# A change to a kernel

A Trainium2 kernel in raw Bass for eight cores. Each change is traced through the code before it is run; then its result is given, and at the end why.

## The inputs

From the reference program:

~~~python
kernel_name = 'mk_dlrm_tower_d1_rec_r8_d5b4e5'
~~~

The reference program's inputs, by name, type and shape, before any split over the cores:

~~~text
dense_ctx: float32 [2048, 16]
ids: int32 [2048, 32]
tbl_0: float32 [1000, 32]
tbl_1: float32 [1000, 32]
tbl_2: float32 [1000, 32]
tbl_3: float32 [125000, 32]
tbl_4: float32 [1000, 32]
tbl_5: float32 [125000, 32]
tbl_6: float32 [1000, 32]
tbl_7: float32 [12500, 32]
tbl_8: float32 [1000, 32]
tbl_9: float32 [125000, 32]
tbl_10: float32 [12500, 32]
tbl_11: float32 [12500, 32]
tbl_12: float32 [125000, 32]
tbl_13: float32 [1000, 32]
tbl_14: float32 [12500, 32]
tbl_15: float32 [125000, 32]
tbl_16: float32 [125000, 32]
tbl_17: float32 [12500, 32]
tbl_18: float32 [1250, 32]
tbl_19: float32 [125000, 32]
tbl_20: float32 [1250, 32]
tbl_21: float32 [12500, 32]
tbl_22: float32 [12500, 32]
tbl_23: float32 [1000, 32]
tbl_24: float32 [1250, 32]
tbl_25: float32 [1250, 32]
tbl_26: float32 [1000, 32]
tbl_27: float32 [1250, 32]
tbl_28: float32 [1000, 32]
tbl_29: float32 [1000, 32]
tbl_30: float32 [1250, 32]
tbl_31: float32 [1000, 32]
W_top1: float32 [145, 512]
b_top1: float32 [512]
W_top2: float32 [512, 256]
b_top2: float32 [256]
W_top3: float32 [256, 1]
L0_rec_W0: float32 [128, 1024]
L0_rec_b0: float32 [128]
L0_rec_W1: float32 [128, 2048]
L0_rec_b1: float32 [128]
L0_rec_W2: float32 [1, 2048]
L0_rec_b2: float32 [1]
~~~

## The kernel

This version passes the check below. Parts that the changes do not touch are left out, as marked.

~~~python
import numpy as np
import concourse.bass as bass
from concourse import mybir
from contextlib import ExitStack
F32 = mybir.dt.float32
F32R = mybir.dt.float32r
I32 = mybir.dt.int32
ALU = mybir.AluOpType
ACT = mybir.ActivationFunctionType
AX = mybir.AxisListType
CORES = 8
B, F, D = 2048 // CORES, 32, 32
O = 128
H = O // 2
DENSE, HID1, HID2 = 16, 512, 256
T = 512
SB = T // D
NQ = B // SB
QUAD = 4
NK = NQ // QUAD
REP = 128 // F
ROT_PAIRS = F // REP // 2
GATHERS = SB * F // 128
SHIFT_S, SHIFT_HALF = 4, F // 2
SHIFT0 = [t % 4 + SHIFT_HALF * (t // 4) for t in range(2 * ROT_PAIRS)]
ROT = 2 * ROT_PAIRS
W0_TILES, W1_TILES, W2_TILES = 4, 16, QUAD
W1_SPLIT = W1_TILES // 2 + 2
AHEAD = 2
STREAM = [("L1", 0, 0), ("L1", 0, 1), ("L1", 1, 0), ("L1", 1, 1), ("L0", 0, 0), ("L1", 2, 0), ("L1", 2, 1), ("L0", 1, 0),
          ("L1", 3, 0), ("L1", 3, 1)]
def forms_of(entry):
    kind, u, half = entry
    return "split" if kind == "L1" and half == 1 and u >= 1 else "whole"
P_RING, PART_RING = 8, 4
X_RING, XG_RING, XQ_RING, XREP_RING, DIRECT_RING = 3, 4, 3, 2, 3
LOW_BACK = 2
AT_Z0, AT_Z1 = 3, 6
AT_H1LO, AT_DIRECT = 7, 7
AT_V = 7
AT_X_MAIN = 9
Z2_PRODUCT, Z2_SUM, Z2_OUT = (1, 3), (1, 5), (1, 6)
WARM_UP = 10
TOP_LOAD_STEP = 2
XS_AT = {0: [3], 1: [6], 3: [8], 4: [9], 5: [10, 11], 6: [12], 7: [13], 8: [14], 9: [15]}
XS_LATE = {0: [4, 5], 1: [7]}
XQ_AT = {1: [0, 1, 2, 3, 4, 5], 2: [6, 7], 4: [8], 5: [9], 6: [10, 11], 7: [12], 8: [13], 9: [14], 10: [15]}
def gather_after(q, g):
    if q < QUAD:
        return None if q < 3 else 1 + g // 2
    n = (q - QUAD) * GATHERS + g
    return 2 + 7 * n // 8 if q < 2 * QUAD else 20 + 2 * (n - QUAD * GATHERS)
TO_HID1, TO_HID2, TO_Y = [(13, 9), (14, 1), (14, 2), (14, 3)], (15, 3), (15, 5)
HID1_OUT, HID2_OUT, Y_OUT = {(14, 3): (0, 1), (14, 7): (2, 3)}, (15, 6), (15, 7)
MLP_BLOCKS = [(0, 3 * QUAD * SB), (3 * QUAD * SB, B)]
LAST_B = MLP_BLOCKS[-1][1] - MLP_BLOCKS[-1][0]
class Slot:
    def __init__(self, entry, step, at):
        (self.kind, self.u, self.half), maker = entry
        self.split = maker == "split"
        self.step, self.at = step, at
        self.q = step + AHEAD if self.kind == "L0" else step
def all_slots():
    layer0, layer1 = ([k for k in STREAM if k[0] == kind] for kind in ("L0", "L1"))
    slots = [Slot((e, forms_of(e)), step, i) for step in range(-AHEAD, 0) for i, e in enumerate(layer0)]
    for q in range(NQ):
        stream = STREAM if q + AHEAD < NQ else layer1
        slots += [Slot((e, forms_of(e)), q, at) for at, e in enumerate(stream)]
    part = 0
    for n, x in enumerate(slots):
        x.n = n + 1
        part += x.split
        x.part = part
    return slots
SLOTS = all_slots()
STEPS = {q: [x for x in SLOTS if x.step == q] for q in range(-AHEAD, NQ)}
PARTS = [x for x in SLOTS if x.split]
FIRST_L1 = next(x.n for x in SLOTS if x.kind == "L1")
def slot_of(kind, q, u, half=0):
    return next(x for x in SLOTS if (x.kind, x.q, x.u, x.half) == (kind, q, u, half))
def last_of(kind, q):
    return [x for x in SLOTS if (x.kind, x.q) == (kind, q)][-1]
def windows(xs, q, first, rows):
    return bass.AP(tensor=xs.tensor, offset=xs.offset + (2 * F * q + first) * T,
                   ap=[[T, F], [SHIFT_S * T, REP], [1, rows * T]])
def scratch_rows(xs, q, n):
    return bass.AP(tensor=xs.tensor, offset=xs.offset + 2 * F * q * T + GATHERS * D * n,
                   ap=[[T, F], [F * T, 2], [1, GATHERS * D]])
def px_unit(q):
    return q if q < QUAD else QUAD - 1 + q // QUAD
def last_chunk(unit):
    return unit if unit < QUAD else QUAD * (unit - QUAD + 2) - 1
PX_AT = {(0, 6): 2, (1, 6): 3, **{(QUAD * k - AHEAD, 8): QUAD - 1 + k for k in range(1, NK)}}
def build(nc, table, ids, dense_ctx, w0_d, w0x_d, w1_d, w2_d, bias_d, ones_d,
          W_top1, b_top1, W_top2, b_top2, W_top3, out):
    ctx = ExitStack()
    with ctx:
        def sb(name, shape, dt=F32):
            return ctx.enter_context(nc.sbuf_tensor(name, shape, dt))
        def ps(name, shape):
            return ctx.enter_context(nc.psum_tensor(name, shape, F32))
        def sem(name):
            return ctx.enter_context(nc.semaphore(name))
        xs = nc.dram_tensor("x_scratch", (NQ, 2 * F, T), F32).ap()
        ids_t = sb("ids_t", [128, NQ * GATHERS + 1], I32)
        idx, base = ids_t[:, 0:NQ * GATHERS], ids_t[:, NQ * GATHERS:NQ * GATHERS + 1]
        XG = sb("XG", [128, XG_RING, GATHERS * D])
        XQ, XQrot = sb("XQ", [128, XQ_RING, T]), sb("XQrot", [128, T])
        xrep = sb("xrep", [128, XREP_RING, T])
        xrot = sb("xrot", [128, X_RING, ROT, T])
        hT_rows = sb("hT_rows", [128, T])
        hT = hT_rows[0:H, :]
        hrep = sb("hrep", [128, 2, 2, T])
        P = sb("P", [128, P_RING, 2, T])
        Phi, Plo = sb("Phi", [128, PART_RING, 2, T], F32R), sb("Plo", [128, PART_RING, 2, T], F32R)
        PX = sb("PX", [128, T])
# ... lines 117 to 121 left out
        ones = sb("ones", [128, QUAD])
        z2m = sb("z2m", [128, NK, QUAD, SB // REP, REP])
        feat = sb("feat", [128, B])
        w0x = sb("w0x", [128, 2, 4, 128])
        w0x_sum, w0x_low = sb("w0x_sum", [128, 4, 128]), sb("w0x_low", [128, 2, 128])
        W0xhi, W0xmix = sb("W0xhi", [128, 4, 128], F32R), sb("W0xmix", [128, 2, 128], F32R)
        W0f, W1f = sb("W0f", [128, W0_TILES, 128]), sb("W1f", [128, W1_TILES, 128])
# ... lines 129 to 131 left out
        bias = sb("bias", [128, 3])
# ... lines 133 to 139 left out
        ones_row, y_last = sb("ones_row", [1, LAST_B]), sb("y_last", [LAST_B, 1])
        bt2_row, wt3_row = (w0x[0:n, r, 0:2, :].rearrange("p q n -> p (q n)") for r, n in ((0, 1), (1, LAST_B)))
        y, hid2_last = xrep[0:1, 0, 0:MLP_BLOCKS[0][1]], xrep[0:LAST_B, 1, 0:HID2]
        w0a, w0b = (hid1[:, 2 * n:2 * n + 2, :].rearrange("p k n -> p (k n)").rearrange("p (t n) -> p t n", n=128)
                    for n in range(2))
        w2 = hid2[:, :, :].rearrange("p k n -> p (k n)").rearrange("p (t n) -> p t n", n=128)
        pz0, pz1, pV = ps("pz0", [128, 2, T]), ps("pz1", [128, 2, T]), ps("pV", [128, 2, T])
        pM = ps("pM", [128, 2, T])
        idx_loaded, idx_ready = sem("idx_loaded"), sem("idx_ready")
        w0_loaded, w0x_loaded, w2_loaded, bias_loaded = (sem("w0_loaded"), sem("w0x_loaded"), sem("w2_loaded"),
                                                         sem("bias_loaded"))
        top_loaded, w1f_loaded = sem("top_loaded"), sem("w1f_loaded")
        w2f_loaded = sem("w2f_loaded")
        w0_sum, w_hi, w_low_rows, w_lo, z2m_zero = (sem("w0_sum"), sem("w_hi"), sem("w_low_rows"), sem("w_lo"),
                                                    sem("z2m_zero"))
        xg_gathered = [sem(f"xg_gathered{r}") for r in range(XG_RING)]
        xs_written = [sem(f"xs_written{r}") for r in range(XG_RING)]
        xq_loaded = [sem(f"xq_loaded{r}") for r in range(XQ_RING)]
        xqrot_loaded = sem("xqrot_loaded")
        xrep_loaded = [sem(f"xrep_loaded{r}") for r in range(XREP_RING)]
        early_loaded = [sem(f"early_loaded{r}") for r in range(X_RING)]
        across_loaded = [sem(f"across_loaded{q}") for q in range(AHEAD)]
        late_loaded = [sem(f"late_loaded{r}") for r in range(X_RING)]
        h_made = sem("h_made")
        h_loaded = [sem(f"h_loaded{r}") for r in range(2)]
        made = sem("made")
        hi_ready, lo_ready, main_done = sem("hi_ready"), sem("lo_ready"), sem("main_done")
        px_made, pxhi_ready, pxlo_ready = sem("px_made"), sem("pxhi_ready"), sem("pxlo_ready")
# ... lines 168 to 175 left out
        TOP_LOADS = 10
        def gathered(q):
            return xg_gathered[q % XG_RING], 16 * GATHERS * (q // XG_RING + 1)
        def written(q):
            return xs_written[q % XG_RING], 16 * REP * (q // XG_RING + 1)
        def write_scratch(engine, q, parts):
            engine.wait_ge(*gathered(q))
            for n in parts:
                engine.dma_start(scratch_rows(xs, q, n), XG[F * n:F * n + F, q % XG_RING, :].unsqueeze(1)
                                 .broadcast_to([F, 2, GATHERS * D])).then_inc(xs_written[q % XG_RING], 16)
        def turn(q, ring):
            return 16 * (q // ring + 1)
        def hid1_psum(blk, m):
            first, end = MLP_BLOCKS[blk]
            n = end - first
            if blk == 0:
                return pM[:, m // 2, n * (m % 2):n * (m % 2) + n]
            return pM[:, m, 0:n] if m < 2 else pz0[:, m % 2, 0:n]
        block = ctx.enter_context(nc.Block())
        @block.sync
        def _(sp):
            def load_xrep(q):
                if q >= XREP_RING:
                    sp.wait_ge(made, last_of("L0", q - XREP_RING).n)
                    if q - XREP_RING < QUAD:
                        sp.wait_ge(px_made, q - XREP_RING + 1)
                sp.wait_ge(*written(q))
                sp.dma_start(xrep[:, q % XREP_RING, :], xs[q, 0:F, :].unsqueeze(1).broadcast_to([F, REP, T])
                             ).then_inc(xrep_loaded[q % XREP_RING], 16)
            def load_early(q):
                if q >= X_RING:
                    sp.wait_ge(made, slot_of("L1", q - X_RING, 1, 1).n)
                sp.wait_ge(*written(q))
                sp.dma_start(xrot[:, q % X_RING, 0:ROT // 2, :].rearrange("p r t -> p (r t)"),
                             windows(xs, q, SHIFT0[0], ROT // 2)).then_inc(early_loaded[q % X_RING], 16)
            def load_across(q):
                sp.wait_ge(*written(q))
                sp.dma_start(xrot[:, q % X_RING, ROT // 2, :], windows(xs, q, SHIFT0[ROT // 2], 1)).then_inc(across_loaded[q], 16)
            def load_late(q):
                if q >= X_RING:
                    sp.wait_ge(made, last_of("L1", q - X_RING).n)
                    if q - X_RING < QUAD:
                        sp.wait_ge(px_made, q - X_RING + 1)
                sp.wait_ge(*written(q))
                first = ROT // 2 + (q < AHEAD)
                sp.dma_start(xrot[:, q % X_RING, first:ROT, :].rearrange("p r t -> p (r t)"),
                             windows(xs, q, SHIFT0[first], ROT - first)).then_inc(late_loaded[q % X_RING], 16)
            def load_xq(q):
                k, c = divmod(q, QUAD)
                rows = slice(F * c, F * c + F)
                if k >= XQ_RING:
                    sp.wait_ge(q_done, k - XQ_RING + 1)
                sp.wait_ge(*written(q))
                sp.dma_start(XQ[rows, k % XQ_RING, :], xs[q, 0:F, :]).then_inc(xq_loaded[k % XQ_RING], 16)
                if k >= 1:
                    if k >= 2:
                        sp.wait_ge(px_made, QUAD + k - 1)
                    sp.dma_start(XQrot[rows, :], xs[q, F // 2:F // 2 + F, :]).then_inc(xqrot_loaded, 16)
            def load_top(n):
                to, of = [(wt1[:, :], W_top1[0:128, :]),
                          (wtz[:, :], W_top1[128:129, :].broadcast_to([128, HID1])),
                          (wtd, W_top1[129:129 + DENSE, :]),
                          (denseT, dense_ctx),
                          (wt2[:, :, :], W_top2.rearrange("(k p) n -> p k n", p=128)),
                          (wt3[:, :, :], W_top3.rearrange("(k p) n -> p k n", p=128)),
                          (bt1[:, :], b_top1.rearrange("(m p) -> p m", p=128)),
                          (bt2[:, :], b_top2.rearrange("(m p) -> p m", p=128)),
                          (bt2_row, b_top2.rearrange("(o n) -> o n", o=1)),
                          (wt3_row, W_top3.rearrange("n o -> o n").broadcast_to([LAST_B, HID2]))][n]
                sp.dma_start(to, of, allow_slow_non_contiguous=True).then_inc(top_loaded, 16)
            sp.dma_start(ids_t[:, :], ids).then_inc(idx_loaded, 16)
            write_scratch(sp, 0, range(REP // 2))
            for q in range(AHEAD):
                load_xrep(q)
                load_early(q)
                load_across(q)
            load_late(0)
            write_scratch(sp, 2, range(REP))
            load_late(1)
            load_xrep(2)
            load_early(2)
            load_late(2)
            for q in range(NQ):
                for c in XS_AT.get(q, []):
                    write_scratch(sp, c, range(REP))
                for c in XQ_AT.get(q, []):
                    load_xq(c)
                if q + X_RING < NQ:
# ... lines 264 to 269 left out
                if 0 <= q - TOP_LOAD_STEP < TOP_LOADS:
                    load_top(q - TOP_LOAD_STEP)
            sp.wait_ge(y_copied, 1)
            sp.dma_start(out[0:MLP_BLOCKS[0][1], :].rearrange("n o -> o n"), y).then_inc(stored, 16)
            sp.wait_ge(y_ready, 1)
            sp.dma_start(out[MLP_BLOCKS[1][0]:B, :], y_last[:, :]).then_inc(stored, 16)
            sp.wait_ge(stored, 16 * len(MLP_BLOCKS))
        @block.gpsimd
        def _(pool):
            def gather(q, g):
                if q >= XG_RING and g == 0:
                    pool.wait_ge(*written(q - XG_RING))
                after = gather_after(q, g)
                if after is not None:
                    pool.wait_ge(made, after)
                n = q * GATHERS + g
                nc.gpsimd.indirect_dma_start(XG[:, q % XG_RING, D * g:D * g + D], None, table,
                                             bass.IndirectOffsetOnAxis(ap=idx[:, n:n + 1], axis=0)
                                             ).then_inc(xg_gathered[q % XG_RING], 16)
            pool.wait_ge(idx_ready, 1)
            for q in range(NQ):
                for g in range(GATHERS):
                    gather(q, g)
        @block.vector
        def _(dve):
            def product(x):
                ring = x.n - 1
                if ring >= P_RING:
                    before = SLOTS[ring - P_RING]
                    if before.split:
                        dve.wait_ge(lo_ready, before.part)
                    else:
                        dve.wait_ge(main_done, before.n)
                pair = xrot[:, x.q % X_RING, 2 * x.u:2 * x.u + 2, :]
                if 2 * x.u < ROT // 2:
                    dve.wait_ge(early_loaded[x.q % X_RING], turn(x.q, X_RING))
                else:
                    dve.wait_ge(late_loaded[x.q % X_RING], turn(x.q, X_RING))
                    if x.q < AHEAD:
                        dve.wait_ge(across_loaded[x.q], 16)
                if x.kind == "L1":
                    dve.wait_ge(h_loaded[x.q % 2], 32 * (x.q // 2 + 1))
                    other = hrep[:, x.q % 2, x.half, :]
                else:
                    dve.wait_ge(xrep_loaded[x.q % XREP_RING], turn(x.q, XREP_RING))
                    other = xrep[:, x.q % XREP_RING, :]
                nc.vector.tensor_tensor(P[:, ring % P_RING, :, :], pair,
                                        other.unsqueeze(1).broadcast_to([128, 2, T]), ALU.mult).then_inc(made, 1)
            def low_part(x):
                if not x.split:
                    return
                dve.wait_ge(hi_ready, x.part)
                whole = P[:, (x.n - 1) % P_RING, :, :]
                r = (x.part - 1) % PART_RING
                nc.vector.tensor_tensor(Plo[:, r, :, :], whole, Phi[:, r, :, :].bitcast(F32),
                                        ALU.subtract).then_inc(lo_ready, 1)
            def px_product(unit):
                if unit >= 1:
                    dve.wait_ge(pxlo_ready, unit)
                if unit < QUAD:
                    if unit < AHEAD:
                        dve.wait_ge(across_loaded[unit], 16)
                    else:
                        dve.wait_ge(late_loaded[unit % X_RING], turn(unit, X_RING))
                    dve.wait_ge(xrep_loaded[unit % XREP_RING], turn(unit, XREP_RING))
                    one, other = xrep[:, unit % XREP_RING, :], xrot[:, unit % X_RING, ROT // 2, :]
                else:
                    k = unit - QUAD + 1
                    dve.wait_ge(xqrot_loaded, 16 * QUAD * k)
                    dve.wait_ge(xq_loaded[k % XQ_RING], QUAD * turn(k, XQ_RING))
                    one, other = XQ[:, k % XQ_RING, :], XQrot[:, :]
                nc.vector.tensor_tensor(PX[:, :], one, other, ALU.mult).then_inc(px_made, 1)
            def px_low(unit):
                dve.wait_ge(pxhi_ready, unit + 1)
                nc.vector.tensor_tensor(PXlo[:, unit % 2, :], PX[:, :], PXhi[:, unit % 2, :].bitcast(F32),
                                        ALU.subtract).then_inc(pxlo_ready, 1)
            def h1_low(q):
                dve.wait_ge(h1_ready, q + 1)
                nc.vector.tensor_tensor(h1[H:128, :], h1f, h1[0:H, :].bitcast(F32),
                                        ALU.subtract).then_inc(h1lo_ready, 1)
            def direct_sum(q):
                dve.wait_ge(z0_read, q + 1)
                dve.wait_ge(z1_read, q + 1)
                nc.vector.tensor_reduce(feat[:, SB * q:SB * q + SB],
                                        direct[:, q % DIRECT_RING, :].rearrange("p (b d) -> p b d", d=D),
                                        AX.X, ALU.add).then_inc(direct_used, 1)
            def z2_product(k):
                if k >= 1:
                    dve.wait_ge(z2_sum, k)
                dve.wait_ge(v_done, QUAD * (k + 1))
                dve.wait_ge(xq_loaded[k % XQ_RING], QUAD * turn(k, XQ_RING))
                nc.vector.tensor_tensor(Qp[:, :], pV[:, k % 2, :], XQ[:, k % XQ_RING, :], ALU.mult).then_inc(q_done, 1)
            dve.wait_ge(idx_loaded, 16)
            nc.vector.tensor_tensor(idx, idx, base.broadcast_to([128, NQ * GATHERS]), ALU.add).then_inc(idx_ready, 1)
            dve.wait_ge(w0_loaded, 16)
            nc.vector.tensor_tensor(W0f[:, :, :], w0a, w0b, ALU.add).then_inc(w0_sum, 1)
            dve.wait_ge(w0x_loaded, 16)
            nc.vector.tensor_tensor(w0x_sum[:, :, :], w0x[:, 0, :, :], w0x[:, 1, :, :], ALU.add).then_inc(w0_sum, 1)
            nc.vector.memset(ones_row[:, :], 1.0)
            nc.vector.memset(z2m[:, :, :, :, :], 0.0).then_inc(z2m_zero, 1)
            dve.wait_ge(w_hi, 1)
            nc.vector.tensor_tensor(w0x_low[:, :, :], w0x_sum[:, 0:2, :], W0xhi[:, 0:2, :].bitcast(F32),
                                    ALU.subtract).then_inc(w_low_rows, 1)
            dve.wait_ge(w_low_rows, 1)
            nc.vector.tensor_tensor(W0xmix[:, :, :], w0x_low[:, :, :], W0xhi[:, 2:4, :].bitcast(F32),
                                    ALU.add).then_inc(w_lo, 1)
            for step in range(-AHEAD, 0):
                for x in STEPS[step]:
                    product(x)
                px_product(step + AHEAD)
                px_low(step + AHEAD)
            dve.wait_ge(w_hi, 2)
            dve.wait_ge(w1f_loaded, 16)
            nc.vector.tensor_tensor(W1lo[:, :, :], W1f[:, W1_SPLIT:W1_TILES, :], W1hi[:, :, :].bitcast(F32),
                                    ALU.subtract).then_inc(w_lo, 1)
            dve.wait_ge(w_hi, 3)
            dve.wait_ge(w2_loaded, 16)
            nc.vector.tensor_tensor(W2lo[:, :, :], w2, W2hi[:, :, :].bitcast(F32), ALU.subtract).then_inc(w_lo, 1)
            order = [x for q in range(NQ) for x in STEPS[q]]
            behind = [None] * LOW_BACK + order
# ... lines 390 to 416 left out
        def _(act):
            def high_part(x):
                if not x.split:
                    return
                if x.part > PART_RING:
                    act.wait_ge(main_done, PARTS[x.part - 1 - PART_RING].n)
                act.wait_ge(made, x.n)
                whole = P[:, (x.n - 1) % P_RING, :, :]
                nc.scalar.copy(Phi[:, (x.part - 1) % PART_RING, :, :], whole).then_inc(hi_ready, 1)
            def px_high(unit):
                act.wait_ge(px_made, unit + 1)
                if unit >= 2:
                    act.wait_ge(z0_done, last_chunk(unit - 2) + 1)
                nc.scalar.copy(PXhi[:, unit % 2, :], PX[:, :]).then_inc(pxhi_ready, 1)
            def z0_out(q):
                act.wait_ge(z0_done, q + 1)
                if q >= 1:
                    act.wait_ge(h_loaded[(q - 1) % 2], 32 * ((q + 1) // 2))
                nc.scalar.activation(hT, pz0[0:H, q % 2, :], ACT.Relu,
                                     bias=b0t[0:H, :]).then_inc(h_made, 1)
                if q >= DIRECT_RING:
                    act.wait_ge(direct_used, q - DIRECT_RING + 1)
                nc.scalar.activation(direct[0:H, q % DIRECT_RING, :], pz0[H:128, q % 2, :], ACT.Relu,
                                     bias=b0t[H:128, :]).then_inc(z0_read, 1)
            def spread_h(q):
                act.wait_ge(h_made, q + 1)
                if q >= 2:
                    act.wait_ge(made, last_of("L1", q - 2).n)
                for half in range(2):
                    act.dma_start(hrep[:, q % 2, half, :], hT[F * half:F * half + F, :].unsqueeze(1)
                                  .broadcast_to([F, REP, T])).then_inc(h_loaded[q % 2], 16)
            def z1_out(q):
                act.wait_ge(main_done, last_of("L1", q).n)
                z = pz1[:, q % 2, :]
                if q >= 1:
                    act.wait_ge(v_done, q)
                if q + 1 < NQ:
                    nc.scalar.activation(h1[0:H, :], z[0:H, :], ACT.Relu, bias=b1t[0:H, :])
                nc.scalar.activation(h1f, z[0:H, :], ACT.Relu, bias=b1t[0:H, :]).then_inc(h1_ready, 1)
                nc.scalar.activation(direct[H:128, q % DIRECT_RING, :], z[H:128, :], ACT.Relu,
                                     bias=b1t[H:128, :]).then_inc(z1_read, 1)
            def z2_out(k):
                act.wait_ge(z2_sum, k + 1)
                if k == 0:
                    act.wait_ge(z2m_zero, 1)
                for b in range(REP):
                    rows = slice(D * b, D * b + D)
                    sums = pV[rows, k % 2, 0:SB // REP * QUAD].rearrange("p (n c) -> p c n", c=QUAD)
                    nc.scalar.activation(z2m[rows, k, :, :, b], sums, ACT.Relu, bias=b2t[rows, :]).then_inc(z2_ready, 1)
            act.dma_start(hid1[:, :, :].rearrange("p k n -> p (k n)"), w0_d).then_inc(w0_loaded, 16)
            act.dma_start(w0x[:, :, :, :].rearrange("p k t n -> p (k t n)"), w0x_d).then_inc(w0x_loaded, 16)
            act.dma_start(bias[:, :], bias_d).then_inc(bias_loaded, 16)
            act.dma_start(W1f[:, :, :], w1_d).then_inc(w1f_loaded, 16)
            act.dma_start(w2, w2_d).then_inc(w2_loaded, 16)
            act.dma_start(W2f[:, :], w2_d[0:H, W2_TILES - 1, :]).then_inc(w2f_loaded, 16)
            act.dma_start(ones[:, :], ones_d).then_inc(ones_loaded, 16)
            act.wait_ge(w0_sum, 2)
            nc.scalar.copy(W0xhi[:, :, :], w0x_sum[:, :, :]).then_inc(w_hi, 1)
            write_scratch(act, 0, range(REP // 2, REP))
            write_scratch(act, 1, range(REP))
            act.wait_ge(w1f_loaded, 16)
            nc.scalar.copy(W1hi[:, :, :], W1f[:, W1_SPLIT:W1_TILES, :]).then_inc(w_hi, 1)
            act.wait_ge(w2_loaded, 16)
            nc.scalar.copy(W2hi[:, :, :], w2).then_inc(w_hi, 1)
            act.wait_ge(bias_loaded, 16)
            for q in range(AHEAD):
                px_high(q)
                z0_out(q)
                spread_h(q)
            def hid1_out(blk, parts=range(HID1 // 128)):
                first, end = MLP_BLOCKS[blk]
                for m in parts:
                    act.wait_ge(hid1_done, 4 * blk + (2 * (m // 2) + 2 if blk == 0 else m + 1))
                    nc.scalar.activation(hid1[:, m, first:end], hid1_psum(blk, m), ACT.Relu,
                                         bias=bt1[:, m:m + 1]).then_inc(hid1_act, 1)
            def hid2_out():
                first, end = MLP_BLOCKS[0]
                for m in range(HID2 // 128):
                    act.wait_ge(hid2_done, m + 1)
                    nc.scalar.activation(hid2[:, m, first:end], pM[:, m, 0:end - first], ACT.Relu,
                                         bias=bt2[:, m:m + 1]).then_inc(hid2_act, 1)
            def y_out():
                act.wait_ge(y_done, 1)
                nc.scalar.copy(y, pM[0:1, 0, 0:MLP_BLOCKS[0][1]]).then_inc(y_copied, 1)
            for q in range(NQ):
                for x in STEPS[q]:
                    high_part(x)
                    if (q, x.at) in PX_AT:
                        px_high(PX_AT[q, x.at])
                    if 1 <= q < NQ - 1 and x.at == AT_Z0:
                        z0_out(q + 1)
                        spread_h(q + 1)
                    if q >= 1 and x.at == AT_Z1:
                        z1_out(q - 1)
                    if q >= QUAD and (q % QUAD, x.at) == Z2_OUT:
                        z2_out(q // QUAD - 1)
# ... lines 513 to 523 left out
        def _(pe):
            def main(x):
                if x.kind == "L0":
                    acc, full_w = pz0[:, x.q % 2, :], W0f[:, 2 * x.u:2 * x.u + 2, :]
                    opens, closes = x.u == 0, False
                    if opens and x.q >= 2:
                        pe.wait_ge(z0_read, x.q - 1)
                else:
                    first = W1_TILES // 2 * x.half + 2 * x.u
                    acc, full_w = pz1[:, x.q % 2, :], W1f[:, first:first + 2, :]
                    split = slice(first - W1_SPLIT, first - W1_SPLIT + 2)
                    opens, closes = (x.u, x.half) == (0, 0), x is last_of("L1", x.q)
                    if opens and x.q >= 2:
                        pe.wait_ge(z1_read, x.q - 1)
                    if x.n == FIRST_L1:
                        pe.wait_ge(w1f_loaded, 16)
                if x.split:
                    r = (x.part - 1) % PART_RING
                    if x.part == 1:
                        pe.wait_ge(w_lo, 2)
                    hi_w, lo_w = W1hi[:, split, :], W1lo[:, split, :]
                    pe.wait_ge(hi_ready, x.part)
                    for t in range(2):
                        nc.tensor.matmul(acc, lo_w[:, t, :], Phi[:, r, t, :], start=opens and t == 0, stop=False)
                        nc.tensor.matmul(acc, hi_w[:, t, :], Phi[:, r, t, :], start=False, stop=False)
                    pe.wait_ge(lo_ready, x.part)
                    for t in range(2):
                        last = nc.tensor.matmul(acc, hi_w[:, t, :], Plo[:, r, t, :], start=False,
                                                stop=closes and t == 1)
                else:
                    pe.wait_ge(made, x.n)
                    for t in range(2):
                        last = nc.tensor.matmul(acc, full_w[:, t, :], P[:, (x.n - 1) % P_RING, t, :],
                                                start=opens and t == 0, stop=closes and t == 1)
                last.then_inc(main_done, 1)
            def x_main(q):
                pe.wait_ge(pxlo_ready, px_unit(q) + 1)
                acc, r = pz0[:, q % 2, :], px_unit(q) % 2
                rows, n = (slice(0, 128), 0) if q < QUAD else (slice(F * (q % QUAD), F * (q % QUAD) + F), 1)
                nc.tensor.matmul(acc, W0xmix[rows, n, :], PXhi[rows, r, :], start=False, stop=False)
                nc.tensor.matmul(acc, W0xhi[rows, n, :], PXlo[rows, r, :], start=False, stop=True).then_inc(z0_done, 1)
# ... lines 565 to 577 left out
            def layer2_sum(k):
                if k == 0:
                    pe.wait_ge(ones_loaded, 16)
                pe.wait_ge(q_done, k + 1)
                for n in range(SB // REP):
                    last = nc.tensor.matmul(pV[:, k % 2, QUAD * n:QUAD * n + QUAD], Qp[:, 128 * n:128 * n + 128],
                                            ones[:, :], start=True, stop=True)
                last.then_inc(z2_sum, 1)
# ... lines 586 to 589 left out
                def dense(m):
                    nc.tensor.matmul(hid1_psum(blk, m), wtd[:, 128 * m:128 * m + 128], denseT[:, first:end],
                                     start=True, stop=False)
                def features(m):
                    nc.tensor.matmul(hid1_psum(blk, m), wt1[:, 128 * m:128 * m + 128], feat[:, first:end],
                                     start=False, stop=False)
                def layer2_sums(m):
                    nc.tensor.matmul(hid1_psum(blk, m), wtz[:, 128 * m:128 * m + 128], z2,
                                     start=False, stop=True).then_inc(hid1_done, 1)
# ... lines 599 to 622 left out
            def to_hid2():
                first, end = MLP_BLOCKS[0]
                for k in range(HID1 // 128):
                    pe.wait_ge(hid1_act, 4)
                    for m in range(HID2 // 128):
                        last = nc.tensor.matmul(pM[:, m, 0:end - first], wt2[:, k, 128 * m:128 * m + 128],
                                                hid1[:, k, first:end], start=k == 0, stop=k == 3)
                        if k == 3:
                            last.then_inc(hid2_done, 1)
            def to_y():
                first, end = MLP_BLOCKS[0]
                pe.wait_ge(hid2_act, 2)
                for k in range(HID2 // 128):
                    last = nc.tensor.matmul(pM[0:1, 0, 0:end - first], wt3[:, k, :], hid2[:, k, first:end],
                                            start=k == 0, stop=k == 1)
                last.then_inc(y_done, 1)
            def last_to_hid2():
                first, end = MLP_BLOCKS[1]
                sums = pz1[0:end - first, 0, 0:HID2]
                for k in range(HID1 // 128):
                    pe.wait_ge(hid1_act, 4 + k + 1)
                    last = nc.tensor.matmul(sums, hid1[:, k, first:end], wt2[:, k, :], start=False, stop=k == 3)
                last.then_inc(hid2_done, 1)
            pe.wait_ge(w0_sum, 1)
            for n in range(WARM_UP):
                nc.tensor.matmul(pz1[:, 0, :], W0f[:, 0, :], W0f[:, :, :].rearrange("p t n -> p (t n)"),
                                 start=True, stop=True)
            for step in range(-AHEAD, 0):
                for x in STEPS[step]:
                    main(x)
                if step == -AHEAD:
                    pe.wait_ge(w_lo, 1)
                x_main(step + AHEAD)
            for q in range(NQ):
                for x in STEPS[q]:
                    main(x)
                    if q + AHEAD < NQ and x.at == AT_X_MAIN:
                        x_main(q + AHEAD)
                    if q >= 1 and x.at == AT_V:
                        if q == 1:
                            pe.wait_ge(w_lo, 3)
                        layer2(q - 1)
                    if q >= QUAD and (q % QUAD, x.at) == Z2_SUM:
                        layer2_sum(q // QUAD - 1)
# ... lines 667 to 674 left out
def rotations():
    i, s = np.divmod(np.arange(128), REP)
    return (i[:, None] + np.array(SHIFT0)[None, :] + SHIFT_S * s[:, None]) % F
def laid_out(inputs):
# ... lines 679 to 687 left out
    w0x = np.zeros((2, 4, 128, O), W0.dtype)
    for term, rows in enumerate((pair[:F // 2], pair[F // 2:])):
        for half in range(2):
            w0x[term, 2 * half, 128 // 2 * half:128 // 2 * (half + 1):REP] = rows
            for c in range(QUAD):
                w0x[term, 2 * half + 1, F * c + F // 2 * half:F * c + F // 2 * (half + 1)] = rows
    w1 = np.concatenate([W1[:, i + F * half, m].transpose(1, 2, 0) for half in range(2)], axis=1)
    w2 = np.zeros((128, W2_TILES, 128), W2.dtype)
    for c in range(QUAD):
        w2[:, c, F * c:F * c + F] = np.concatenate([W2, W2])
    tables = [np.asarray(inputs[f"tbl_{n}"]) for n in range(F)]
    first_row = np.cumsum([0] + [t.shape[0] for t in tables[:-1]])
    shared = {"table": np.concatenate(tables), "w1": w1, "w2": w2,
              "w0": np.concatenate([w0a, w0b], axis=1).reshape(128, -1), "w0x": w0x.transpose(2, 0, 1, 3).reshape(128, -1),
              "ones": np.kron(np.eye(QUAD, dtype=np.float32), np.ones((F, 1), np.float32)),
              "bias": np.stack([np.broadcast_to(np.asarray(inputs["L0_rec_b" + n]), 128) for n in "012"], axis=1)}
    for name in ("W_top1", "b_top1", "W_top2", "b_top2", "W_top3"):
        shared[name] = np.asarray(inputs[name])
    shared = {name: np.ascontiguousarray(a) for name, a in shared.items()}
    ids = np.asarray(inputs["ids"]).reshape(CORES, B, F)
    ids = ids.reshape(CORES, NQ, REP, GATHERS, F).transpose(0, 2, 4, 1, 3).reshape(CORES, 128, -1)
    base = np.broadcast_to(np.tile(first_row, REP).astype(ids.dtype)[:, None], (CORES, 128, 1))
    ids = np.concatenate([ids, base], axis=2)
    dense = np.asarray(inputs["dense_ctx"]).reshape(CORES, B, DENSE).transpose(0, 2, 1)
    own = [{"ids": np.ascontiguousarray(ids[c]), "dense": np.ascontiguousarray(dense[c])} for c in range(CORES)]
    return shared, own
def kernel(**inputs):
    import concourse.bacc as bacc
    from concourse.bass_utils import run_bass_kernel_spmd
    shared, own = laid_out(inputs)
    nc = bacc.Bacc("TRN2", target_bir_lowering=False, num_devices=CORES)
    d = {name: nc.dram_tensor("in_" + name, a.shape, mybir.dt.from_np(a.dtype), kind="ExternalInput").ap()
         for name, a in {**shared, **own[0]}.items()}
    out = nc.dram_tensor("y_out", (B, 1), F32, kind="ExternalOutput").ap()
    build(nc, d["table"], d["ids"], d["dense"], d["w0"], d["w0x"], d["w1"], d["w2"], d["bias"], d["ones"],
          d["W_top1"], d["b_top1"], d["W_top2"], d["b_top2"], d["W_top3"], out)
    maps = [{"in_" + name: a for name, a in {**shared, **mine}.items()} for mine in own]
    r = run_bass_kernel_spmd(nc, maps, core_ids=list(range(CORES)))
    return np.concatenate([core["y_out"] for core in r.results])
~~~

## The check

Each version is built for the chip and then run in the instruction-level simulator with its race detector on. The run must end, and the outputs must be finite and agree with the reference within bounds. A version can fail by a data race, a semaphore race, a deadlock, NaN or inf, wrong values, a read of memory that it has not written, or a refusal by the build. The simulator fills memory that was never written with NaN and refuses most reads of bytes that still belong to an earlier tile. The race detector takes semaphore waits and drains, with what follows from them, as order. Queue order serves between TensorE's matmuls and transposes, except in the row-tile case below; on another engine it does not order a compute instruction's write after an earlier compute instruction's read, whatever the distance. It also counts as data races, when nothing orders them, two engines on one PSUM bank and 32-partition quadrant, reads included; two matmuls from different row tiles of one tiling mode into one bank and quadrant; and two Pool instructions in which different Q7 cores both read or both write the same 16 partitions, the cores being counted from each operand's start partition. A wait on an engine's compute instruction covers its earlier compute instructions. Most reads of SBUF or PSUM bytes last written under another tensor's name are refused, padding included.

## Change 1, to the kernel above

~~~diff
--- before.py
+++ after.py
@@ -27,10 +27,13 @@
 W0_TILES, W1_TILES, W2_TILES = 4, 16, QUAD
 W1_SPLIT = W1_TILES // 2 + 2
 AHEAD = 2
-STREAM = [("L1", 0, 0), ("L1", 0, 1), ("L1", 1, 0), ("L1", 1, 1), ("L0", 0, 0), ("L1", 2, 0), ("L1", 2, 1), ("L0", 1, 0),
-          ("L1", 3, 0), ("L1", 3, 1)]
+PICKS = 2 + ROT // 2
+LAYER1 = [("L1", u, half, 0) for u in range(ROT_PAIRS) for half in range(2)]
+STREAM = LAYER1[0:4] + [("L0", 0, 0, 2)] + LAYER1[4:6] + [("L0", 1, 0, 2)] + LAYER1[6:8]
+FIRST_STREAM = (LAYER1[0:4] + [("L0", 0, 0, 1), ("L0", 1, 0, 1)] + LAYER1[4:6] + [("L0", 0, 0, 2)] + LAYER1[6:8]
+                + [("L0", 1, 0, 2)])
 def forms_of(entry):
-    kind, u, half = entry
+    kind, u, half, _ = entry
     return "split" if kind == "L1" and half == 1 and u >= 1 else "whole"
 P_RING, PART_RING = 8, 4
 X_RING, XG_RING, XQ_RING, XREP_RING, DIRECT_RING = 3, 4, 3, 2, 3
@@ -38,7 +41,8 @@
 AT_Z0, AT_Z1 = 3, 6
 AT_H1LO, AT_DIRECT = 7, 7
 AT_V = 7
-AT_X_MAIN = 9
+AT_X_MAIN = {**{(q, 9): q + AHEAD for q in range(1, NQ - AHEAD)}, (0, 6): 1, (0, 11): 2}
+AT_FIRST_Z0 = 7
 Z2_PRODUCT, Z2_SUM, Z2_OUT = (1, 3), (1, 5), (1, 6)
 WARM_UP = 10
 TOP_LOAD_STEP = 2
@@ -56,16 +60,15 @@
 LAST_B = MLP_BLOCKS[-1][1] - MLP_BLOCKS[-1][0]
 class Slot:
     def __init__(self, entry, step, at):
-        (self.kind, self.u, self.half), maker = entry
-        self.split = maker == "split"
+        self.kind, self.u, self.half, ahead = entry
+        self.split = forms_of(entry) == "split"
         self.step, self.at = step, at
-        self.q = step + AHEAD if self.kind == "L0" else step
+        self.q = step + ahead
 def all_slots():
-    layer0, layer1 = ([k for k in STREAM if k[0] == kind] for kind in ("L0", "L1"))
-    slots = [Slot((e, forms_of(e)), step, i) for step in range(-AHEAD, 0) for i, e in enumerate(layer0)]
+    slots = [Slot(e, -1, u) for u, e in enumerate([("L0", 0, 0, 1), ("L0", 1, 0, 1)])]
     for q in range(NQ):
-        stream = STREAM if q + AHEAD < NQ else layer1
-        slots += [Slot((e, forms_of(e)), q, at) for at, e in enumerate(stream)]
+        stream = FIRST_STREAM if q == 0 else STREAM if q + AHEAD < NQ else LAYER1
+        slots += [Slot(e, q, at) for at, e in enumerate(stream)]
     part = 0
     for n, x in enumerate(slots):
         x.n = n + 1
@@ -73,7 +76,7 @@
         x.part = part
     return slots
 SLOTS = all_slots()
-STEPS = {q: [x for x in SLOTS if x.step == q] for q in range(-AHEAD, NQ)}
+STEPS = {q: [x for x in SLOTS if x.step == q] for q in range(-1, NQ)}
 PARTS = [x for x in SLOTS if x.split]
 FIRST_L1 = next(x.n for x in SLOTS if x.kind == "L1")
 def slot_of(kind, q, u, half=0):
@@ -90,8 +93,8 @@
     return q if q < QUAD else QUAD - 1 + q // QUAD
 def last_chunk(unit):
     return unit if unit < QUAD else QUAD * (unit - QUAD + 2) - 1
-PX_AT = {(0, 6): 2, (1, 6): 3, **{(QUAD * k - AHEAD, 8): QUAD - 1 + k for k in range(1, NK)}}
-def build(nc, table, ids, dense_ctx, w0_d, w0x_d, w1_d, w2_d, bias_d, ones_d,
+PX_AT = {(0, 5): 1, (0, 10): 2, (1, 6): 3, **{(QUAD * k - AHEAD, 8): QUAD - 1 + k for k in range(1, NK)}}
+def build(nc, table, ids, dense_ctx, w0_d, w0x_d, w1_d, w2_d, bias_d, ones_d, pick_d,
           W_top1, b_top1, W_top2, b_top2, W_top3, out):
     ctx = ExitStack()
     with ctx:
@@ -143,13 +146,17 @@
         w0a, w0b = (hid1[:, 2 * n:2 * n + 2, :].rearrange("p k n -> p (k n)").rearrange("p (t n) -> p t n", n=128)
                     for n in range(2))
         w2 = hid2[:, :, :].rearrange("p k n -> p (k n)").rearrange("p (t n) -> p t n", n=128)
+        pick = P[:, P_RING - 1, :, :].rearrange("p t n -> p (t n)").rearrange("p (k n) -> p k n", n=128)
         pz0, pz1, pV = ps("pz0", [128, 2, T]), ps("pz1", [128, 2, T]), ps("pV", [128, 2, T])
         pM = ps("pM", [128, 2, T])
+        first_xrep = pM[:, 1, :]
+        first_xrot = [pz1[:, 0, :], pz1[:, 1, :], pV[:, 0, :], pV[:, 1, :], pM[:, 0, :]]
         idx_loaded, idx_ready = sem("idx_loaded"), sem("idx_ready")
         w0_loaded, w0x_loaded, w2_loaded, bias_loaded = (sem("w0_loaded"), sem("w0x_loaded"), sem("w2_loaded"),
                                                          sem("bias_loaded"))
         top_loaded, w1f_loaded = sem("top_loaded"), sem("w1f_loaded")
-        w2f_loaded = sem("w2f_loaded")
+        w2f_loaded, pick_loaded = sem("w2f_loaded"), sem("pick_loaded")
+        pick_done, first_copied, h_spread = sem("pick_done"), sem("first_copied"), sem("h_spread")
         w0_sum, w_hi, w_low_rows, w_lo, z2m_zero = (sem("w0_sum"), sem("w_hi"), sem("w_low_rows"), sem("w_lo"),
                                                     sem("z2m_zero"))
         xg_gathered = [sem(f"xg_gathered{r}") for r in range(XG_RING)]
@@ -158,7 +165,7 @@
         xqrot_loaded = sem("xqrot_loaded")
         xrep_loaded = [sem(f"xrep_loaded{r}") for r in range(XREP_RING)]
         early_loaded = [sem(f"early_loaded{r}") for r in range(X_RING)]
-        across_loaded = [sem(f"across_loaded{q}") for q in range(AHEAD)]
+        across_loaded = {q: sem(f"across_loaded{q}") for q in (1, 2)}
         late_loaded = [sem(f"late_loaded{r}") for r in range(X_RING)]
         h_made = sem("h_made")
         h_loaded = [sem(f"h_loaded{r}") for r in range(2)]
@@ -185,6 +192,8 @@
                                  .broadcast_to([F, 2, GATHERS * D])).then_inc(xs_written[q % XG_RING], 16)
         def turn(q, ring):
             return 16 * (q // ring + 1)
+        def turn_past_first(q, ring):
+            return 16 * ((q + ring - 1) // ring)
         def hid1_psum(blk, m):
             first, end = MLP_BLOCKS[blk]
             n = end - first
@@ -217,7 +226,7 @@
                     if q - X_RING < QUAD:
                         sp.wait_ge(px_made, q - X_RING + 1)
                 sp.wait_ge(*written(q))
-                first = ROT // 2 + (q < AHEAD)
+                first = ROT // 2 + (q < X_RING)
                 sp.dma_start(xrot[:, q % X_RING, first:ROT, :].rearrange("p r t -> p (r t)"),
                              windows(xs, q, SHIFT0[first], ROT - first)).then_inc(late_loaded[q % X_RING], 16)
             def load_xq(q):
@@ -244,16 +253,18 @@
                           (wt3_row, W_top3.rearrange("n o -> o n").broadcast_to([LAST_B, HID2]))][n]
                 sp.dma_start(to, of, allow_slow_non_contiguous=True).then_inc(top_loaded, 16)
             sp.dma_start(ids_t[:, :], ids).then_inc(idx_loaded, 16)
-            write_scratch(sp, 0, range(REP // 2))
-            for q in range(AHEAD):
-                load_xrep(q)
-                load_early(q)
-                load_across(q)
+            sp.dma_start(P[:, P_RING - 1, :, :].rearrange("p t n -> p (t n)"), pick_d).then_inc(pick_loaded, 16)
+            write_scratch(sp, 0, range(REP))
             load_late(0)
+            write_scratch(sp, 1, range(REP))
+            load_xrep(1)
+            load_early(1)
+            load_across(1)
             write_scratch(sp, 2, range(REP))
             load_late(1)
             load_xrep(2)
             load_early(2)
+            load_across(2)
             load_late(2)
             for q in range(NQ):
                 for c in XS_AT.get(q, []):
@@ -277,6 +288,8 @@
         @block.gpsimd
         def _(pool):
             def gather(q, g):
+                if q == XG_RING and g == 0:
+                    pool.wait_ge(pick_done, PICKS)
                 if q >= XG_RING and g == 0:
                     pool.wait_ge(*written(q - XG_RING))
                 after = gather_after(q, g)
@@ -301,17 +314,24 @@
                     else:
                         dve.wait_ge(main_done, before.n)
                 pair = xrot[:, x.q % X_RING, 2 * x.u:2 * x.u + 2, :]
-                if 2 * x.u < ROT // 2:
-                    dve.wait_ge(early_loaded[x.q % X_RING], turn(x.q, X_RING))
+                if 2 * x.u >= ROT // 2:
+                    dve.wait_ge(late_loaded[x.q % X_RING], turn(x.q, X_RING))
+                    if x.q in across_loaded:
+                        dve.wait_ge(across_loaded[x.q], 16)
+                elif x.q == 0:
+                    dve.wait_ge(first_copied, 2 * x.u + 2)
                 else:
-                    dve.wait_ge(late_loaded[x.q % X_RING], turn(x.q, X_RING))
-                    if x.q < AHEAD:
-                        dve.wait_ge(across_loaded[x.q], 16)
-                if x.kind == "L1":
-                    dve.wait_ge(h_loaded[x.q % 2], 32 * (x.q // 2 + 1))
+                    dve.wait_ge(early_loaded[x.q % X_RING], turn_past_first(x.q, X_RING))
+                if x.kind == "L1" and x.q == 0:
+                    dve.wait_ge(h_spread, x.half + 1)
+                    other = pV[:, x.half, :]
+                elif x.kind == "L1":
+                    dve.wait_ge(h_loaded[x.q % 2], 2 * turn_past_first(x.q, 2))
                     other = hrep[:, x.q % 2, x.half, :]
+                elif x.q == 0:
+                    other = first_xrep
                 else:
-                    dve.wait_ge(xrep_loaded[x.q % XREP_RING], turn(x.q, XREP_RING))
+                    dve.wait_ge(xrep_loaded[x.q % XREP_RING], turn_past_first(x.q, XREP_RING))
                     other = xrep[:, x.q % XREP_RING, :]
                 nc.vector.tensor_tensor(P[:, ring % P_RING, :, :], pair,
                                         other.unsqueeze(1).broadcast_to([128, 2, T]), ALU.mult).then_inc(made, 1)
@@ -327,12 +347,17 @@
                 if unit >= 1:
                     dve.wait_ge(pxlo_ready, unit)
                 if unit < QUAD:
-                    if unit < AHEAD:
-                        dve.wait_ge(across_loaded[unit], 16)
+                    if unit == 0:
+                        dve.wait_ge(first_copied, ROT // 2 + 1)
+                        one = first_xrep
                     else:
-                        dve.wait_ge(late_loaded[unit % X_RING], turn(unit, X_RING))
-                    dve.wait_ge(xrep_loaded[unit % XREP_RING], turn(unit, XREP_RING))
-                    one, other = xrep[:, unit % XREP_RING, :], xrot[:, unit % X_RING, ROT // 2, :]
+                        if unit in across_loaded:
+                            dve.wait_ge(across_loaded[unit], 16)
+                        else:
+                            dve.wait_ge(late_loaded[unit % X_RING], turn(unit, X_RING))
+                        dve.wait_ge(xrep_loaded[unit % XREP_RING], turn_past_first(unit, XREP_RING))
+                        one = xrep[:, unit % XREP_RING, :]
+                    other = xrot[:, unit % X_RING, ROT // 2, :]
                 else:
                     k = unit - QUAD + 1
                     dve.wait_ge(xqrot_loaded, 16 * QUAD * k)
@@ -373,11 +398,10 @@
             dve.wait_ge(w_low_rows, 1)
             nc.vector.tensor_tensor(W0xmix[:, :, :], w0x_low[:, :, :], W0xhi[:, 2:4, :].bitcast(F32),
                                     ALU.add).then_inc(w_lo, 1)
-            for step in range(-AHEAD, 0):
-                for x in STEPS[step]:
-                    product(x)
-                px_product(step + AHEAD)
-                px_low(step + AHEAD)
+            for x in STEPS[-1]:
+                product(x)
+            px_product(0)
+            px_low(0)
             dve.wait_ge(w_hi, 2)
             dve.wait_ge(w1f_loaded, 16)
             nc.vector.tensor_tensor(W1lo[:, :, :], W1f[:, W1_SPLIT:W1_TILES, :], W1hi[:, :, :].bitcast(F32),
@@ -430,8 +454,10 @@
                 nc.scalar.copy(PXhi[:, unit % 2, :], PX[:, :]).then_inc(pxhi_ready, 1)
             def z0_out(q):
                 act.wait_ge(z0_done, q + 1)
-                if q >= 1:
-                    act.wait_ge(h_loaded[(q - 1) % 2], 32 * ((q + 1) // 2))
+                if q == 1:
+                    act.wait_ge(h_spread, 2)
+                elif q >= 2:
+                    act.wait_ge(h_loaded[(q - 1) % 2], 2 * turn_past_first(q - 1, 2))
                 nc.scalar.activation(hT, pz0[0:H, q % 2, :], ACT.Relu,
                                      bias=b0t[0:H, :]).then_inc(h_made, 1)
                 if q >= DIRECT_RING:
@@ -472,17 +498,16 @@
             act.dma_start(ones[:, :], ones_d).then_inc(ones_loaded, 16)
             act.wait_ge(w0_sum, 2)
             nc.scalar.copy(W0xhi[:, :, :], w0x_sum[:, :, :]).then_inc(w_hi, 1)
-            write_scratch(act, 0, range(REP // 2, REP))
-            write_scratch(act, 1, range(REP))
+            for t in range(ROT // 2 + 1):
+                act.wait_ge(pick_done, t + 2)
+                nc.scalar.copy(xrot[:, 0, t, :], first_xrot[t]).then_inc(first_copied, 1)
             act.wait_ge(w1f_loaded, 16)
             nc.scalar.copy(W1hi[:, :, :], W1f[:, W1_SPLIT:W1_TILES, :]).then_inc(w_hi, 1)
+            px_high(0)
+            act.wait_ge(bias_loaded, 16)
+            z0_out(0)
             act.wait_ge(w2_loaded, 16)
             nc.scalar.copy(W2hi[:, :, :], w2).then_inc(w_hi, 1)
-            act.wait_ge(bias_loaded, 16)
-            for q in range(AHEAD):
-                px_high(q)
-                z0_out(q)
-                spread_h(q)
             def hid1_out(blk, parts=range(HID1 // 128)):
                 first, end = MLP_BLOCKS[blk]
                 for m in parts:
@@ -503,7 +528,7 @@
                     high_part(x)
                     if (q, x.at) in PX_AT:
                         px_high(PX_AT[q, x.at])
-                    if 1 <= q < NQ - 1 and x.at == AT_Z0:
+                    if q < NQ - 1 and x.at == (AT_Z0 if q else AT_FIRST_Z0):
                         z0_out(q + 1)
                         spread_h(q + 1)
                     if q >= 1 and x.at == AT_Z1:
@@ -645,19 +670,27 @@
                 last.then_inc(hid2_done, 1)
             pe.wait_ge(w0_sum, 1)
             for n in range(WARM_UP):
-                nc.tensor.matmul(pz1[:, 0, :], W0f[:, 0, :], W0f[:, :, :].rearrange("p t n -> p (t n)"),
+                nc.tensor.matmul(pz0[:, 1, :], W0f[:, 0, :], W0f[:, :, :].rearrange("p t n -> p (t n)"),
                                  start=True, stop=True)
-            for step in range(-AHEAD, 0):
-                for x in STEPS[step]:
-                    main(x)
-                if step == -AHEAD:
-                    pe.wait_ge(w_lo, 1)
-                x_main(step + AHEAD)
+            pe.wait_ge(pick_loaded, 16)
+            pe.wait_ge(*gathered(0))
+            for k, to in enumerate([first_xrep] + first_xrot):
+                for n in range(REP):
+                    rows, cols = slice(F * n, F * n + F), slice(GATHERS * D * n, GATHERS * D * n + GATHERS * D)
+                    last = nc.tensor.matmul(to[:, cols], pick[rows, k, :], XG[rows, 0, :], start=True, stop=True)
+                last.then_inc(pick_done, 1)
+            for x in STEPS[-1]:
+                main(x)
+            pe.wait_ge(w_lo, 1)
+            x_main(0)
+            pe.wait_ge(h_made, 1)
+            for half in range(2):
+                nc.tensor.matmul(pV[:, half, :], pick[0:H, PICKS + half, :], hT, start=True, stop=True).then_inc(h_spread, 1)
             for q in range(NQ):
                 for x in STEPS[q]:
                     main(x)
-                    if q + AHEAD < NQ and x.at == AT_X_MAIN:
-                        x_main(q + AHEAD)
+                    if (q, x.at) in AT_X_MAIN:
+                        x_main(AT_X_MAIN[q, x.at])
                     if q >= 1 and x.at == AT_V:
                         if q == 1:
                             pe.wait_ge(w_lo, 3)
@@ -692,6 +725,13 @@
             for c in range(QUAD):
                 w0x[term, 2 * half + 1, F * c + F // 2 * half:F * c + F // 2 * (half + 1)] = rows
     w1 = np.concatenate([W1[:, i + F * half, m].transpose(1, 2, 0) for half in range(2)], axis=1)
+    pick = np.zeros((128, PICKS + 2, 128), np.float32)
+    for k in range(PICKS):
+        of = np.arange(128) // REP if k == 0 else m[:, k - 1]
+        for n in range(REP):
+            pick[F * n + of, k, np.arange(128)] = 1
+    for half in range(2):
+        pick[F * half + np.arange(128) // REP, PICKS + half, np.arange(128)] = 1
     w2 = np.zeros((128, W2_TILES, 128), W2.dtype)
     for c in range(QUAD):
         w2[:, c, F * c:F * c + F] = np.concatenate([W2, W2])
@@ -699,7 +739,7 @@
     first_row = np.cumsum([0] + [t.shape[0] for t in tables[:-1]])
     shared = {"table": np.concatenate(tables), "w1": w1, "w2": w2,
               "w0": np.concatenate([w0a, w0b], axis=1).reshape(128, -1), "w0x": w0x.transpose(2, 0, 1, 3).reshape(128, -1),
-              "ones": np.kron(np.eye(QUAD, dtype=np.float32), np.ones((F, 1), np.float32)),
+              "pick": pick.reshape(128, -1), "ones": np.kron(np.eye(QUAD, dtype=np.float32), np.ones((F, 1), np.float32)),
               "bias": np.stack([np.broadcast_to(np.asarray(inputs["L0_rec_b" + n]), 128) for n in "012"], axis=1)}
     for name in ("W_top1", "b_top1", "W_top2", "b_top2", "W_top3"):
         shared[name] = np.asarray(inputs[name])
@@ -719,7 +759,7 @@
     d = {name: nc.dram_tensor("in_" + name, a.shape, mybir.dt.from_np(a.dtype), kind="ExternalInput").ap()
          for name, a in {**shared, **own[0]}.items()}
     out = nc.dram_tensor("y_out", (B, 1), F32, kind="ExternalOutput").ap()
-    build(nc, d["table"], d["ids"], d["dense"], d["w0"], d["w0x"], d["w1"], d["w2"], d["bias"], d["ones"],
+    build(nc, d["table"], d["ids"], d["dense"], d["w0"], d["w0x"], d["w1"], d["w2"], d["bias"], d["ones"], d["pick"],
           d["W_top1"], d["b_top1"], d["W_top2"], d["b_top2"], d["W_top3"], out)
     maps = [{"in_" + name: a for name, a in {**shared, **mine}.items()} for mine in own]
     r = run_bass_kernel_spmd(nc, maps, core_ids=list(range(CORES)))
~~~

### Trace

1. The diff, in order.
- STREAM entries gain an ahead field. FIRST_STREAM has 12 entries. PICKS = 2 + 8//2 = 6.
- AT_X_MAIN becomes a map, AT_FIRST_Z0 = 7, and PX_AT gains (0,5) and (0,10).
- Slot and all_slots: the prologue is one step, -1, with two L0 slots for q = 0.
- `pick` aliases P[:, 7]. `first_xrep` is pM bank 1. `first_xrot` is pz1 banks 0 and 1, pV banks 0 and 1, and pM bank 0.
- New semaphores: pick_loaded, pick_done, first_copied, h_spread. across_loaded is now for q = 1, 2.
- SP: pick load, all chunk 0 and 1 scratch writes, no early or xrep load for q = 0, and late loads skip a row for q < 3.
- Pool: gather(4, 0) waits for pick_done 6.
- DVE: products and px_product take q = 0 operands from PSUM or ACT copies, with new counts.
- ACT: five copies into xrot[:, 0, 0:5], z0_out(0) without spread_h(0), and W2hi moved behind it.
- PE: warm-up into pz0 bank 1, 24 pick matmuls, and two h_spread matmuls.
- Host: pick array and argument.

2. Does `pick` fit its alias? P[:, 7] holds 2 x 512 = 1024 fp32 per partition. `pick` holds PICKS + 2 = 8 matrices of 128 columns, also 1024. SP writes it and PE waits for pick_loaded 16. It fits, and it is written under the tensor P.

3. Can a product overwrite `pick` too early? Slots n = 1, 2 are step -1 and n = 3..14 are step 0. Ring 7 is n = 8, with no ring wait since ring < 8. DVE has by then passed n = 4 (L1, half 1), which waits `h_spread, x.half + 1` = 2. The second h_spread matmul is PE's last reader of `pick`, and a wait on it covers the earlier ones. Closed by that wait.

4. XG slot 0: PE reads it after `pe.wait_ge(*gathered(0))`, 64 increments. Its next writer is gather(4, 0), which waits pick_done 6, the end of the sixth group, and written(0). Ordered.

5. The pick matmuls by hand. GATHERS = 16*32//128 = 4, so GATHERS*D = 128. For k = 0, `to` is pM[:, 1, :], one whole 2 KiB bank (512 fp32).
- n = 0: operands at partitions 0-31, output columns 0-127.
- n = 1: operands at partitions 32-63, columns 128-255.
- n = 2: partitions 64-95, columns 256-383.
- n = 3: partitions 96-127, columns 384-511.
Each output spans all 128 partitions, hence all four quadrants of the same bank. k = 1 repeats this in pz1 bank 0, a middle trip k = 3 in pV bank 0, and k = 5 in pM bank 0.

6. Is anything placed between n = 0 and n = 1? The inner loop is `last = nc.tensor.matmul(to[:, cols], pick[rows, k, :], XG[rows, 0, :], start=True, stop=True)`, and the increment stands after the loop, on n = 3 only. PE waits for nothing between the four. The contraction has 32 rows, and the operands' start partitions 0, 32, 64, 96 put them in four row groups: the Trainium skill's TensorE page says the row position follows where lhsT and rhs start, and that such tiles run concurrently.

7. Do disjoint columns save it? The Trainium skill's PSUM page says that different row tiles cannot access one bank at the same time, that software must synchronise them, and that two such writes in one bank and quadrant raised the collision error at four or more fp32 columns. Here each writes 128 columns. The check names exactly this pair as a data race, with queue order not serving across row tiles. Nothing orders n = 0 against n = 1, so the pair is unordered in every one of the six groups.

8. Does the passing code have the same shape? x_main for q >= 4 uses a 32-row slice, but both its matmuls take the same rows into a given bank, behind 128-row matmuls of another tiling mode; the next q goes to the other pz0 bank. No neighbouring pair there has different 32-row tiles in one bank. The new loop has such pairs, and nothing between them like PE's wait for `z0_read`, which stands between `x_main` of q and of q + 2 in one pz0 bank.

9. The h_spread matmuls use partitions 0-63 into pV banks 0 and 1, one per bank. They wait h_made 1, which on ACT follows the five copies, so the pV readings are finished. Each bank sees a single tile here. Layer2's reuse of pV is partly unseen, but PE reaches step 1 after waiting on q = 0 products through made and lo_ready, so DVE's pV reads are behind it.

10. ACT and DVE bank sharing: ACT copy t waits pick_done t + 2, after group t + 1 has ended. While ACT reads pz1, pV or pM bank 0, DVE reads only pM bank 1. PE is then in another bank. Each q = 0 product has one PSUM input and one SBUF pair, which is legal. Closed.

11. Ring counts. turn_past_first(1, 3) = 16, (3, 3) = 16, (4, 3) = 32: the first early load of ring slot 0 is q = 3, so 16 is right. For xrep, q = 2 gives 16 and q = 3 gives 32, matching. h_loaded for q = 1 and q = 2 both want 32, each the first pair of DMAs on its slot. load_late for q = 0, 1, 2 starts at row 5; row 4 comes from ACT copy 4 or load_across(1), (2). px_product(0) waits first_copied 5. All agree.

12. Prologue progress: px_product(0) precedes DVE's w_hi 2 wait, ACT reaches px_high(0) after W1hi, pxlo_ready lets x_main(0) run, then z0_out(0), h_made, h_spread and W2hi (w_hi 3). No cycle in the printed lines. x_main(1) at (0,6) precedes ACT's z0_out(1) at 7; the DVE call sites of px_product in the loop are left out.

13. Weighing: buffers, counts and the prologue chain hold. The one finding is step 7, which rests on instruction order alone, is present on every schedule, and comes in the kernel's first pick group, ahead of any dependent value. The forecast is a data race reported between the row-tile matmuls n = 0 and n = 1 into pM bank 1.

Verdict before the run: it fails with a data race (chance of passing: 6 in 100).

### Result

The version failed with a data race.

~~~text
PsumBankConflict: PSUM bank conflict (core 0): PE WRITE(pM) and the earlier PE WRITE(pM) both use PSUM bank 7, partitions 0-31, and nothing orders them: the earlier instruction is PE instruction #11 and engine PE is only synchronized with PE instructions through #0. PSUM collision: two Tensor Engine matmuls from different row tiles (stationary operands at SBUF partitions 0 and 32, tiling mode 32x128) write the same PSUM bank quadrant (partitions 0-127 and 0-127) without ordering. The PE array runs different row tiles of one tiling mode concurrently; on trn2 this is NRT error 1004 (PSUM_COLLISION) at 4 or more fp32 columns per matmul and silently wrong sums at 1-2 columns.
Prior Instruction I-1958 :  PE Matmult wait:S[xg_gathered0]>=64 out=[dt.float32@pM_set+512:[[1024, 128], [1, 128]]] in=[dt.float32@XG_set:[[512, 32], [1, 128]], dt.float32@P_set+7168:[[8192, 32], [1, 128]]] start_tensor_calc=True stop_tensor_calc=True tile_size=(32, 128) tile_position=(0, 0) 
Current Instruction I-1959 :  PE Matmult out=[dt.float32@pM_set+640:[[1024, 128], [1, 128]]] in=[dt.float32@XG_set+16384:[[512, 32], [1, 128]], dt.float32@P_set+269312:[[8192, 32], [1, 128]]] start_tensor_calc=True stop_tensor_calc=True tile_size=(32, 128) tile_position=(32, 0) 
~~~

## Trying a fix

Steps 5 to 7 found this fault. The message's I-1958 and I-1959 are n = 0 and n = 1 at k = 0: row tiles 0 and 32 writing pM bank 1, which it calls PSUM bank 7. A repair can order tiles n on each bank; one wait per row tile suffices once n is outermost.

~~~diff
--- before.py
+++ after.py
@@ -158,4 +158,5 @@
         w2f_loaded, pick_loaded = sem("w2f_loaded"), sem("pick_loaded")
         pick_done, first_copied, h_spread = sem("pick_done"), sem("first_copied"), sem("h_spread")
+        pick_rows = sem("pick_rows")
         w0_sum, w_hi, w_low_rows, w_lo, z2m_zero = (sem("w0_sum"), sem("w_hi"), sem("w_low_rows"), sem("w_lo"),
                                                     sem("z2m_zero"))
@@ -675,9 +676,14 @@
             pe.wait_ge(pick_loaded, 16)
             pe.wait_ge(*gathered(0))
-            for k, to in enumerate([first_xrep] + first_xrot):
-                for n in range(REP):
-                    rows, cols = slice(F * n, F * n + F), slice(GATHERS * D * n, GATHERS * D * n + GATHERS * D)
+            for n in range(REP):
+                rows, cols = slice(F * n, F * n + F), slice(GATHERS * D * n, GATHERS * D * n + GATHERS * D)
+                if n >= 1:
+                    pe.wait_ge(pick_rows, n)
+                for k, to in enumerate([first_xrep] + first_xrot):
                     last = nc.tensor.matmul(to[:, cols], pick[rows, k, :], XG[rows, 0, :], start=True, stop=True)
-                last.then_inc(pick_done, 1)
+                    if n == REP - 1:
+                        last.then_inc(pick_done, 1)
+                if n < REP - 1:
+                    last.then_inc(pick_rows, 1)
             for x in STEPS[-1]:
                 main(x)
~~~

Each wait on pick_rows covers all six matmuls of the preceding row tile, so no two row tiles meet unordered in a bank. pick_done still rises six times, on the last row tile in order of k, so the waits of ACT and Pool keep their meaning. One semaphore is added, within the kernel's budget if the left-out lines declare few. The main risk is a second fault in PSUM reuse or in left-out calls, hidden so far by this early stop. Chance of passing: 80 in 100.

The patched version passed the check.

The pass confirms that the three waits order the row tiles on every bank and that the new prologue ends with right values; the patched version was not run on a chip. The patch cures the fault. It gives up overlap: no two row tiles run together even in different banks, and ACT's first copy, which waits for pick_done 2, now comes only after the first three row tiles have written all six banks. Giving each row tile banks of its own would also remove this collision, but `first_xrep` and `first_xrot` are read as whole banks, so their readers would have to change.

## Why change 1 failed

The rule comes from the check's statement and the Trainium skill's PSUM page: different row tiles of one tiling mode may not write one bank and quadrant unordered, whatever their columns. Before the change the prologue had no 32-row matmuls; chunk 0 reached `xrep` and `xrot` by DMA through `x_scratch`.

A chip would be harmed: the PSUM page measured error 1004 at four or more fp32 columns, and these have 128. This kernel on a chip: not run.

The trace in hindsight. The forecast was right, and steps 5 to 7 decided it.

Step 10 holds for the time of the ACT copies, which is what it speaks of. Step 0's L1 products for q = 0 do read `other = pV[:, x.half, :]`, but only after h_spread, and the ACT copies are over by then, because h_made 1 comes after them on ACT.

The counts in steps 2, 5 and 11 recompute correctly: 1024 fp32, 128 columns, 16 and 32. Step 9 touched partly unseen `layer2`, and step 12 the omitted DVE loop; neither carried the verdict. The failing run stopped in the pick loop and tested nothing after it. The patched version ran to the end, which agrees with what both steps expected.

To carry over. When a change splits a matmul into row tiles, such as 32-row slices of the contraction, check that matmuls from different row tiles of one tiling mode write different PSUM banks or different 32-partition quadrants, or are ordered by a semaphore wait or a drain. Disjoint columns of one bank and TensorE queue order do not protect them.
